# A change to a kernel

A Trainium2 kernel in raw Bass. Each change is traced through the code before it is run; then its result is given, and at the end why.

## The inputs

From the reference program:

~~~python
kernel_name = 'mk_conv_preact_d2_conv_nhwc256_51bfb6'
~~~

The reference program's inputs, by name, type and shape:

~~~text
x: float32 [2, 128, 256, 256]
L0_conv_w_in: float32 [768, 256]
L0_conv_b_in: float32 [768]
L0_conv_w_out: float32 [256, 256]
L0_conv_b_out: float32 [256]
L1_conv_w_f1: float32 [128, 128]
L1_conv_b_f1: float32 [128]
L1_conv_w_f2: float32 [64, 128]
L1_conv_b_f2: float32 [64]
L1_conv_w_v: float32 [128, 128]
L1_conv_b_v: float32 [128]
~~~

## The kernel

This version passes the check below. Parts that the changes do not touch are left out, as marked.

~~~python
import numpy as np
import concourse.bass as bass
from concourse import mybir
from contextlib import ExitStack
def preact_attention_warp_kernel(nc, x, w_in_t, b_in_cols, b_in_v, w_out_t, b_out_rows,
                                 w_f1_t, b_f1_col, w_f2_t, b_f2_rows, w_v_t, b_v_rows,
                                 grid_rows, unit_shift, row_pick, head_rows, half_sign, cell_bias, out):
    f32 = mybir.dt.float32
    i32 = mybir.dt.int32
    ALU = mybir.AluOpType
    ACT = mybir.ActivationFunctionType
    X = mybir.AxisListType.X
    ds = bass.ds
    B, T, F, C = x.shape
    P = 128
    NF, NC_ = F // P, C // P
    HEADS, BAND = 4, 16
    D = C // HEADS
    SCALE = float(D) ** -0.5
    WIN = P + 2 * BAND
# ... lines 21 to 24 left out
    H, W = F, C
    WH = 32
    CI = T // WH
    ENTRY = 4 * CI
    WW = 26
    NG = WH - WW
# ... lines 31 to 33 left out
    TR = 4
    TCH = H // TR
    UR, UC = 16, 32
    BR = P // UC
    UB = UR // BR
    TX = W // UC
    UNITS = (H // UR) * TX
    QR, QT = 20, 19
# ... lines 42 to 51 left out
    VR = 32
# ... lines 53 to 57 left out
    x1 = nc.dram_tensor("x1_scratch", [B, T, F, C], f32).ap()
    tables = [nc.dram_tensor(f"neighbour_table_{b}", [H * W * NG, ENTRY], f32).ap() for b in range(B)]
    windows = [nc.dram_tensor(f"window_table_{b}", [WW, XE, YE * CI], f32).ap() for b in range(B)]
    bf16 = mybir.dt.bfloat16
    ctx = ExitStack()
    with ctx:
        def sb(name, shape, dt=f32):
            return ctx.enter_context(nc.sbuf_tensor(name, shape, dt))
        def sem(name):
            return ctx.enter_context(nc.semaphore(name))
# ... lines 68 to 84 left out
        stats_space, rows_space, att_space, vrows_space, warp_space = (space(at) for at in (0, 0, 11264, 9216, 0))
        win = sb("win", [P, NC_, 3 * C])
        wout = sb("wout", [P, NC_, C])
        bqk = sb("bqk", [P, 6])
        bv_in = sb("bv_in", [P, C])
        bo = sb("bo", [P, C])
# ... lines 91 to 94 left out
        wv = sb("wv", [P, T])
        bv = sb("bv", [P, T])
        ident = sb("ident", [P, P])
        averager = sb("averager", [P, P])
        mask = sb("mask", [P, 2, WIN])
        grid = sb("grid", [P, UR * UC])
        shift = sb("shift", [P, UNITS])
# ... lines 102 to 111 left out
        tile_step = sb("tile_step", [P, UNITS // TX // 2])
        y_step = sb("y_step", [P, UNITS // TX])
        posw = sb("posw", [P, P])
        selector = sb("selector", [P, WW, P], bf16)
        rows_in = stats_space([P, 2, SR, C])
# ... lines 117 to 122 left out
        diag = sb("diag", [P, NC_, P])
        mean_c = [sb(f"mean_c{k}", [P, C]) for k in range(2)]
        rstd_c = [sb(f"rstd_c{k}", [P, C]) for k in range(2)]
        att_scale = sb("att_scale", [P, B, NC_])
        att_shift = sb("att_shift", [P, B, NC_])
        x_in = att_space([P, 2, NF, C])
        xn = att_space([P, NC_, F])
        qk = att_space([P, 4, F])
        v = att_space([P, 2, NF, C])
        sm = att_space([P, HEADS, 2, WIN])
        nmax = sb("nmax", [P, HEADS, 2])
        ex = att_space([P, HEADS, 2, WIN])
        esum = sb("esum", [P, HEADS, 2])
        rsum = sb("rsum", [P, HEADS, 2])
        PSTEP = F + WLO[1]
# ... lines 138 to 144 stand in the diff
        t_in0 = sb("t_in0", [P, W])
        t_u0 = sb("t_u0", [P, W + 1])
        entries = sb("entries", [P, TR, 2, NG * ENTRY])
        vrows = vrows_space([P, 2, 2, WW, VR, CI])
        w_in = sb("w_in", [P, 4, UR, UC])
        w_u = sb("w_u", [P, UR, UC])
        hmid = sb("hmid", [P, UB * P])
# ... lines 152 to 157 left out
        bias = sb("bias", [P, UNITS])
        x_off = sb("x_off", [1, TX, WW])
        y_off = sb("y_off", [1, UNITS // TX // 2, WW])
        x_off_i = sb("x_off_i", [1, TX, WW], i32)
        y_off_i = sb("y_off_i", [1, UNITS // TX // 2, WW], i32)
# ... lines 163 to 203 left out
        pair_bank = [ctx.enter_context(nc.psum_tensor(f"banks{k}", [P, 2, 512], f32)) for k in (0, 2, 4)]
        bank = [pair_bank[k // 2][:, k % 2, :] for k in range(6)]
        bank += [ctx.enter_context(nc.psum_tensor(f"bank{k}", [P, 512], f32)) for k in (6, 7)]
# ... lines 207 to 218 left out
        x_loaded = [sem(f"x_loaded{k}") for k in range(2)]
        xt_done = sem("xt_done")
        xn_ready = sem("xn_ready")
        qk_done = sem("qk_done")
        qk_ready = sem("qk_ready")
        v_done = sem("v_done")
        v_ready = sem("v_ready")
        scores_done = sem("scores_done")
        max_ready = sem("max_ready")
        exp_done = sem("exp_done")
        prob_ready = sem("prob_ready")
        pt_done = sem("pt_done")
        pt_ready = [sem("pt_ready_even"), sem("pt_ready_odd")]
# ... lines 232 to 237 stand in the diff
        t_loaded = [sem(f"t_loaded{k}") for k in range(2)]
        t0_loaded = sem("t0_loaded")
        t_u_ready = sem("t_u_ready")
        t_u0_ready = sem("t_u0_ready")
        value_done = sem("value_done")
        top_ready = sem("top_ready")
# ... lines 244 to 267 left out
        flag_ready = sem("flag_ready")
# ... lines 269 to 292 left out
        HIDDEN_AT, FLOW_AT, TRANSPOSES_AT, TURN_AT, COUNT_AT = 2, 3, 4, 6, STEPS_U - 1
        RELU_AT, HATS_AT = 3, STEPS_U - 2
        FINISH_AT = 7
        PREP_QUOTA = (2, 0, 0, 0, 1, 2, 2, 1, 3, 2, 3, 2, 2) + (0,) * (STEPS_U - 13)
        COMBINE_QUOTA = (1, 2, 2) + (0,) * (STEPS_U - 3)
        AGAIN = -(-YT // VR)
# ... lines 299 to 305 stand in the diff
            k, at = (3 + h % 2, z * WIN) if z < 3 else (5, h % 2 * WIN)
            return bank[k][:, at:at + WIN]
        def wait(eng, s, value):
            if not (isinstance(value, int) and value <= 0):
                eng.wait_ge(s, value)
        class Chain:
            def __init__(self, eng, s, base):
                self.eng, self.s, self.base, self.n = eng, s, base, 0
            def link(self, ins):
                self.n += 1
                ins.then_inc(self.s, 1)
                self.eng.wait_ge(self.s, self.base + self.n)
            def later(self, ins):
                self.n += 1
                ins.then_inc(self.s, 1)
                yield
                self.eng.wait_ge(self.s, self.base + self.n)
            def mark(self, ins):
                self.n += 1
                ins.then_inc(self.s, 1)
            def settle(self):
                yield
                self.eng.wait_ge(self.s, self.base + self.n)
        class Steps(Chain):
            def __init__(self, eng, s, base, begun):
                Chain.__init__(self, eng, s, base)
                self.begun = begun
            def link(self, ins):
                Chain.link(self, ins)
                self.eng.sem_inc(self.begun, 1)
        def schedule(eng, stats_body, stats_end, front, step, att_loads, table_begin, table_chunk,
                     table_end, warp_begin, warp_unit, warp_end):
            for b in range(B):
                stats_body(2 * b, 0)
                with eng.Fori(1, SCH // 2) as i:
                    stats_body(2 * b, i)
                stats_end(2 * b)
# ... lines 343 to 350 stand in the diff
                    stats_body(2 * b + 1, i)
                stats_end(2 * b + 1)
                table_begin(b)
                def group(g, par):
                    for j in range(JG):
                        table_chunk(b, g, par, j, 0), table_chunk(b, g, par, j, 1)
                for g in range(PEEL):
                    group(g, g % 2)
                if NGR - 2 > PEEL:
                    with eng.Fori(PEEL // 2, NGR // 2 - 1) as i:
                        group(2 * i, 0), group(2 * i + 1, 1)
                group(NGR - 2, 0), group(NGR - 1, 1)
                table_end(b)
                warp_begin(b)
                def warp_pairs(first, last=False):
                    for par in (0, 1):
                        for k in (0, 1):
                            warp_unit(b, first + par, par, k, last=last and par == 1 and k == 1)
                warp_pairs(0)
                with eng.Fori(1, PAIRS // 2 - 1) as i:
                    warp_pairs(2 * i)
                warp_pairs(PAIRS - 2, last=True)
                warp_end(b)
# ... lines 374 to 379 left out
        def begins(pair, k):
            return isinstance(pair, int) and pair == 0 and k == 0
# ... lines 382 to 388 left out
        def hats_y(k, part):
            lo, hi = HY_PARTS[part]
            return hy[:, k, lo * 2 * UB:hi * 2 * UB, :]
        def stats_source(s):
            src = (x if s % 2 == 0 else x1)[s // 2]
# ... lines 394 to 396 left out
        def _(sp):
            for dst, src in ((win, w_in_t.rearrange("(k p) o -> p k o", p=P)),
                             (wout, w_out_t.rearrange("(k p) o -> p k o", p=P)),
                             (bqk, b_in_cols), (bv_in, b_in_v), (bo, b_out_rows), (wf1, w_f1_t),
# ... lines 401 to 403 left out
                sp.dma_start(dst.ap(), src).then_inc(consts_loaded, 16)
            def stats_body(s, i):
                src = stats_source(s)
                if s % 2 and isinstance(i, int) and i == 0:
                    for k in range(2):
                        sp.wait_ge(x1_stored[k], 16 * (T // 2) * (s // 2 + 1))
                for k in range(2):
                    wait(sp, rows_read, s * SCH + 2 * i + k - 1)
                    sp.dma_start(rows_in[:, k], src[:, ds((2 * i + k) * SR, SR), :]).then_inc(rows_loaded[k], 16)
# ... lines 413 to 427 stand in the diff
                for k in range(2):
                    sp.wait_ge(x1_stored[k], 16 * (T // 2) * (b + 1))
                sp.wait_ge(rows_read, (2 * b + 2) * SCH)
                if b:
                    sp.wait_ge(t_u_ready, b * TCH)
                    sp.wait_ge(t_u0_ready, b)
                sp.dma_start(t_in0[:, :], x1[b, :, 0, :]).then_inc(t0_loaded, 16)
                load_t(b, 0, 0)
                load_t(b, 1, 1)
            def table_chunk(b, group, par, j, k):
                pair = JG * group + j
                c = 2 * pair + k
                if not (isinstance(c, int) and c + 2 >= TCH):
                    sp.wait_ge(t_u_ready, b * TCH + c + 1)
# ... lines 442 to 444 left out
            def store_windows(b, group, par):
                sp.wait_ge(vrows_ready, (b * (H // VR) + group + 1) * VR)
                for x0, q, np_ in ((0, 0, P), (P, 1, P), (W, 0, XW)):
                    for below in (0, H):
                        if below and not (isinstance(group, int) and group * VR < YT):
                            continue
                        rows = min(VR, YT - group * VR) if below else VR
                        dst = windows[b].rearrange("h x y -> x h y")[x0:x0 + np_, :, ds((group * VR + below) * CI, rows * CI)]
                        sp.dma_start(dst, vrows[0:np_, par, q].rearrange("p h y c -> p h (y c)")[:, :, 0:rows * CI]
                                     ).then_inc(vrows_stored[par], 16)
            def load_w(b, pair, par, k):
                ty, tx = tile_at(pair, k)
                sp.dma_start(w_in[:, 2 * par + k], x1[b, :, ds(ty * UR, UR), ds(tx * UC, UC)]
                             ).then_inc(w_loaded[2 * par + k], 16)
            def load_windows(b, pair, par, heads):
                cells = windows[b].rearrange("h x e -> (h x e)")
                last = ((WW - 1) * XE + W - 1) * YE * CI + (H - 1) * CI
                for h in heads:
                    _, at = nc.values_load_multi_w_load_instructions(window_at[0:1, par, h:h + 2], engines=[sp.engine],
                                                                     min_val=0, max_val=last)
                    for j in range(2):
                        span = cells[ds(at[j], ((XW - 1) * YE + QT + HR) * CI)]
                        both = bass.AP(span.tensor, span.offset, [[QT * CI, 2], [YE * CI, XW], [1, HR * CI]])
                        sp.dma_start(win_v[:, par, h + j, :], both).then_inc(v_loaded[par], 16)
            def store_tile(b, pair, k):
                ty, tx = tile_at(pair, k)
                sp.wait_ge(y_ready, b * UNITS + 2 * pair + k + 1)
                sp.dma_start(out[b, :, ds(ty * UR, UR), ds(tx * UC, UC)],
                             y_out[:, k].rearrange("p (r c) -> p r c", c=UC)).then_inc(y_stored[k], 16)
            def warp_begin(b):
                load_w(b, 0, 0, 0)
                load_w(b, 0, 0, 1)
                for k in range(2):
                    sp.wait_ge(vrows_stored[k], 16 * (b + 1) * N_VSTORES[k])
                sp.wait_ge(offsets_ready, b * PAIRS + 1)
                sp.sem_inc(windows_begun, 1)
                load_windows(b, 0, 0, range(0, WW, 2))
            def warp_unit(b, pair, par, k, last=False):
                more = not (isinstance(pair, int) and pair + 1 >= PAIRS)
                if more:
                    load_w(b, pair + 1, 1 - par, k)
                    if k == 0:
                        wait(sp, window_done, (b * UNITS + 2 * pair) * STEPS_U)
                        sp.sem_inc(windows_begun, 1)
                        sp.wait_ge(offsets_ready, b * PAIRS + pair + 2)
                        sp.sem_inc(windows_begun, 1)
                    load_windows(b, pair + 1, 1 - par, range(0, WW, 2)[k::2])
                if not begins(pair, k):
                    done, _, k_done = ahead(pair, par, k)
                    store_tile(b, done, k_done)
            def warp_end(b):
# ... lines 496 to 502 stand in the diff
                sp.wait_ge(x1_stored[k], 16 * (T // 2) * B)
            for k in range(TR):
                sp.wait_ge(table_stored[k], 16 * (H // TR) * B)
        @block.gpsimd
        def _(pool):
            chain = Chain(pool, pool_chain, 0)
# ... lines 509 to 513 left out
            for k in range(2):
                for sign in (1, -1):
                    chain.link(pool.affine_select(out=mask[:, k, :], in_=mask[:, k, :], compare_op=ALU.is_ge,
                                                  fill=MASKED, base=BAND + sign * (k * P - WLO[k]),
                                                  pattern=[[-sign, WIN]], channel_multiplier=sign))
            pool.memset(prob[:, :, :], 0.0).then_inc(consts_built, 1)
# ... lines 520 to 527 left out
            chain.link(pool.iota(tile_step[:, :], pattern=[[2 * UR, UNITS // TX // 2]], base=0, channel_multiplier=0,
                                 allow_small_or_imprecise_dtypes=True))
            chain.link(pool.iota(y_step[:, :], pattern=[[UR, UNITS // TX]], base=0, channel_multiplier=0,
                                 allow_small_or_imprecise_dtypes=True))
            chain.link(pool.memset(ones_col[:, :], 1.0))
            chain.link(pool.tensor_scalar(head_cells[:, :], head_cells[:, :], float(XE * YE), None, ALU.mult))
# ... lines 534 to 536 left out
            def floor_of(ch, dst, src, left):
                ch.link(pool.tensor_copy(fb_i[:, :, :], src))
                ch.link(pool.tensor_copy(dst, fb_i[:, :, :]))
                ch.link(pool.tensor_tensor(left, src, dst, ALU.subtract))
                ch.link(pool.tensor_scalar(fb_low[:, :, :], left, 0.0, None, ALU.is_lt))
                ch.link(pool.tensor_tensor(dst, dst, fb_low[:, :, :], ALU.subtract))
# ... lines 543 to 595 left out
            def unit(b, pair, k):
                m = b * UNITS + 2 * pair + k
                pool.wait_ge(idx_ready, m + 1)
                wait(pool, near_read, m - 1)
# ... lines 600 to 605 left out
                pool.wait_ge(flag_ready, m + 1)
# ... lines 607 to 626 left out
        def _(dve):
# ... lines 628 to 630 left out
            for g in range(P // WH):
                dve.tensor_scalar(posw[:, g * WH:(g + 1) * WH], both[:, :, 0 if g else 1], W / 2.0, None, ALU.mult)
            dve.tensor_tensor(selector[:, :, :], heads_of[:, :].unsqueeze(2).to_broadcast([P, WW, P]),
                              halves_of[:, :].unsqueeze(1).to_broadcast([P, WW, P]), ALU.mult)
            dve.tensor_scalar(head_off[:, :], head_cells[:, :], float(CI), None, ALU.mult).then_inc(grid_chain, 1)
            def stats_body(s, i):
# ... lines 637 to 641 left out
            def stats_end(s):
                ch = Chain(dve, stats_chain, s // 2 * sum(STATS_LINKS) + s % 2 * STATS_LINKS[0])
# ... lines 644 to 649 left out
                ch.link(dve.tensor_copy(g_mean[:, :], bank[1][:, 0:GROUPS]))
                ch.link(dve.tensor_tensor(spread[:, :], part_mean[:, :], g_mean[:, :], ALU.subtract))
                ch.link(dve.tensor_tensor(spread[:, :], spread[:, :], spread[:, :], ALU.mult))
                dve.tensor_tensor(spread[:, :], spread[:, :], part_mv[:, :, 1], ALU.add).then_inc(part_ready, 1)
                dve.wait_ge(averaged, 2 * s + 2)
                dve.tensor_scalar(g_rstd[:, :], bank[1][:, 0:GROUPS], EPS, None, ALU.add).then_inc(var_ready, 1)
                dve.wait_ge(std_ready, s + 1)
                ch.link(dve.reciprocal(g_rstd[:, :], g_rstd[:, :]))
                per_c = [P, GROUPS, GS]
                dve.tensor_copy(mean_c[s % 2][:, :].rearrange("p (g k) -> p g k", k=GS),
                                g_mean[:, :].unsqueeze(2).to_broadcast(per_c))
                last = dve.tensor_copy(rstd_c[s % 2][:, :].rearrange("p (g k) -> p g k", k=GS),
                                       g_rstd[:, :].unsqueeze(2).to_broadcast(per_c))
# ... lines 663 to 667 left out
                wide = [P, NC_, P]
                idb = ident[:, :].unsqueeze(1).to_broadcast(wide)
                ch.link(dve.tensor_tensor(diag[:, :, :], rstd_c[s % 2][:, :].rearrange("p (k q) -> p k q", q=P),
                                          idb, ALU.mult))
                ch.link(dve.tensor_reduce(att_scale[:, b, :], diag[:, :, :], X, ALU.add))
                ch.link(dve.tensor_tensor(diag[:, :, :], mean_c[s % 2][:, :].rearrange("p (k q) -> p k q", q=P),
                                          diag[:, :, :], ALU.mult))
                dve.tensor_reduce(att_shift[:, b, :], diag[:, :, :], X, ALU.add, negate=True
# ... lines 676 to 690 stand in the diff
                        ins = dve.scalar_tensor_tensor(sm[:, h, w, :], scores_of(h, w), SCALE, mask[:, w, :], ALU.mult, ALU.add)
# ... lines 692 to 715 stand in the diff
                return dve.tensor_tensor(dst, dst, rstd_c[s % 2][:, :].unsqueeze(1).to_broadcast(shape), ALU.mult)
            def table_begin(b):
                ch = Chain(dve, table_begin_chain, b * 2)
                dve.wait_ge(stats_ready, 2 * b + 2)
                dve.wait_ge(t0_loaded, 16 * (b + 1))
                if b:
                    dve.wait_ge(value_done, b * (H + 1))
                ch.link(dve.tensor_tensor(t_u0[:, 0:W], t_in0[:, :], mean_c[1][:, :], ALU.subtract))
                ch.link(dve.tensor_tensor(t_u0[:, 0:W], t_u0[:, 0:W], rstd_c[1][:, :], ALU.mult))
                dve.tensor_copy(t_u0[:, W:W + 1], t_u0[:, 0:1]).then_inc(t_u0_ready, 1)
                table_norm(b, 0, 0)
            def table_norm(b, pair, k):
                c = 2 * pair + k
                m = b * TCH + c
                ch = Chain(dve, table_chain, m * TABLE_LINKS)
                dve.wait_ge(t_loaded[k], 16 * (b * (TCH // 2) + pair + 1))
                wait(dve, value_done, b * (H + 1) + c * TR - TR)
                ch.link(normalise(ch, t_u[:, k, :, 0:W], t_in[:, k], 2 * b + 1, [P, TR, W]))
                dve.tensor_copy(t_u[:, k, :, W:W + 1], t_u[:, k, :, 0:1]).then_inc(t_u_ready, 1)
            def table_chunk(b, group, par, j, k):
                pair = JG * group + j
                c = 2 * pair + k
                if not (isinstance(c, int) and c + 1 >= TCH):
                    table_norm(b, pair + k, 1 - k)
                if b and isinstance(c, int) and c == 0:
                    dve.wait_ge(entry_ready, b * H)
                for r in range(TR):
                    row = c * TR + r
                    dve.wait_ge(value_done, b * (H + 1) + row + 1)
                    if j == 0 and k == 0 and r == 0:
                        wait(dve, vrows_stored[par], 16 * (b * N_VSTORES[par] + 3 * (group // 2) + 3 * (
                            min(group // 2, AGAINS[par]) if isinstance(group, int) else AGAINS[par])))
                    window_rows(r, par, (2 * j + k) * TR + r)
                    wait(dve, table_stored[r], 16 * (b * TCH + c))
                    table_top(r, r)
            def window_rows(k, par, slot):
                dve.tensor_tensor(vrows[:, par, :, :, slot, :],
                                  bank[2 + k][:, 0:2 * T].rearrange("p (q h c) -> p q h c", q=2, c=CI)[:, :, 0:WW, :],
                                  bv[:, 0:WW * CI].rearrange("p (h c) -> p h c", c=CI).unsqueeze(1)
                                  .to_broadcast([P, 2, WW, CI]), ALU.add).then_inc(vrows_ready, 1)
            def table_top(k, slot_bank):
                per = [P, 2, NG, CI]
                shift_by = bv[:, WW * CI:].rearrange("p (h c) -> p h c", c=CI).unsqueeze(1).to_broadcast(per)
                here = bank[2 + slot_bank][:, 0:2 * T].rearrange("p (q h c) -> p q h c", q=2, c=CI)[:, :, WW:, :]
                right = bank[2 + slot_bank][:, 2 * T:2 * T + 2 * NG * CI].rearrange("p (q h c) -> p q h c", q=2, c=CI)
                for s, src in enumerate((here, right)):
                    dst = entries[:, k].rearrange("p q (h e) -> p q h e", e=ENTRY)[:, :, :, s * CI:(s + 1) * CI]
                    last = dve.tensor_tensor(dst, src, shift_by, ALU.add)
# ... lines 764 to 772 left out
            def find_centres(b):
# ... lines 774 to 779 left out
                dve.tensor_tensor(w_u[:, :, :], w_u[:, :, :], rstd, ALU.mult).then_inc(mean_ready, 1)
                dve.wait_ge(hmid_ready, b * (UNITS + 1) + 1)
# ... lines 782 to 821 left out
            def prep(b, pair, par, k):
# ... lines 823 to 829 left out
                dve.tensor_tensor(w_u[:, :, :], w_u[:, :, :], rstd, ALU.mult).then_inc(w_u_ready, 1)
# ... lines 831 to 845 left out
                wait(dve, unit_fetched, m - 1)
# ... lines 847 to 866 left out
                wait(dve, prod_ready, (m - 1) * STEPS_U)
# ... lines 868 to 895 left out
            def take_count(m, k):
                dve.wait_ge(counted, m + 1)
                dve.tensor_copy(flag[0:1, k:k + 1], bank[6][0:1, 256:257]).then_inc(flag_ready, 1)
# ... lines 899 to 902 left out
            def finish(b, pair, par, k):
                m = b * UNITS + 2 * pair + k
                dve.wait_ge(warped_t, m + 1)
                wait(dve, y_stored[k], 16 * (b * PAIRS + pair))
# ... lines 907 to 912 left out
            def warp_unit(b, pair, par, k, last=False):
                m = b * UNITS + 2 * pair + k
                first = begins(pair, k)
# ... lines 916 to 918 left out
                def add_up(i):
                    dve.wait_ge(prod_ready, m * STEPS_U + i + 1)
                    dve.tensor_reduce(warped[:, k, :, 2 * i * CI:2 * (i + 1) * CI],
                                      prod[:, step_at(par, k, i) % 2].rearrange("p (u e y) -> p u e y", u=UB, y=QR),
                                      X, ALU.add).then_inc(reduced, 1)
                for i in range(STEPS_U):
                    for part in (0, 1):
                        if i == HY_PARTS[part][0]:
                            dve.wait_ge(hy_ready, 2 * m + part + 1)
                    dve.wait_ge(window_done, m * STEPS_U + i + 1)
                    wait(dve, reduced, m * STEPS_U + i - 1)
                    taps = window_bank(par, k, i)[:, :, :].rearrange("p b (q e) -> p (b q) e", e=SPOT)[:, :, 0:QR * CI]
                    dve.tensor_tensor(prod[:, step_at(par, k, i) % 2].rearrange("p (q c y) -> p q c y", c=CI, y=QR),
                                      taps.rearrange("p q (y c) -> p q c y", c=CI),
                                      hy[:, k, i * 2 * UB:(i + 1) * 2 * UB, :].unsqueeze(2)
                                      .to_broadcast([P, 2 * UB, CI, QR]), ALU.mult).then_inc(prod_ready, 1)
                    if i:
                        add_up(i - 1)
                    if i == 0:
                        take_count(m, k)
                        if k == 0 and not (isinstance(pair, int) and pair + 2 >= PAIRS):
# ... lines 940 to 945 left out
                    if i == FINISH_AT and not first:
# ... lines 947 to 950 left out
            def combine(b, pair, k):
                m = b * UNITS + 2 * pair + k
                dve.wait_ge(gathered[b][k], 16 * NGH * (pair + 1))
                dve.tensor_tensor(gprod[:, :, :].rearrange("p h (n c) -> p (h n) c", c=CI),
                                  near[:, k].rearrange("p u h (n c) -> p (u h n) c", c=CI),
                                  wts[:, k].rearrange("p u h y x -> p (u h y x)").unsqueeze(2)
                                  .to_broadcast([P, UB * NG * 4, CI]), ALU.mult).then_inc(near_read, 1)
                yield
                dve.wait_ge(near_read, m + 1)
                for u in range(UB):
                    last = dve.tensor_reduce(warped[:, k, u, WW * CI:],
                                             gprod[:, u * NG:(u + 1) * NG].rearrange("p h (n c) -> p h c n", c=CI),
                                             X, ALU.add)
# ... lines 964 to 967 left out
            schedule(dve, stats_body, stats_end, front, step, nothing, table_begin, table_chunk,
                     table_end, warp_begin, warp_unit, warp_end)
        @block.tensor
        def _(pe):
            pe.wait_ge(consts_loaded, N_LOADED)
            pe.wait_ge(consts_built, N_BUILT)
            def nothing(*a, **k):
                pass
            def stats_end(s):
                for k, src in enumerate((part_mean, spread)):
# ... lines 978 to 992 stand in the diff
                        for q in range(NF):
                            for c in range(NC_):
                                last = nc.tensor.matmul(bank[1][:, q * C:(q + 1) * C], xn[:, c, q * P:(q + 1) * P],
                                                        win[:, c, 2 * C:3 * C], start=(c == 0), stop=(c == NC_ - 1))
                        last.then_inc(v_done, 1)
                        pe.wait_ge(qk_ready, 4 * n + 2)
                    for c in range(NC_):
# ... lines 1000 to 1007 stand in the diff
                    if (h, w) == (3, 1):
                        pe.wait_ge(scores_done, 4 * n + 3)
                    ins = nc.tensor.matmul(scores_of(h, w), qk[lo:lo + D, h // 2, w * P:(w + 1) * P],
# ... lines 1011 to 1018 stand in the diff
                        pe.wait_ge(max_ready, (n + 1) * HEADS)
                    if h == 3:
                        pe.wait_ge(pt_ready[0], 2 * n + 1)
                    for w in range(2):
                        for j in range(2):
                            at = j * F + w * P
                            base = w * PSTEP - (WLO[w] if w else 0) + j * P
                            ins = nc.tensor.transpose(bank[3 + h % 3][:, at:at + P], prob[:, h, base:base + P],
                                                      ident[:, :])
                    ins.then_inc(pt_done, 1)
                pe.wait_ge(v_ready, n + (1 if last else 2))
                for h in range(HEADS):
                    pe.wait_ge(pt_ready[h % 2], 2 * n + h // 2 + 1)
                    lo = h % 2 * D
                    for j in range(2):
                        ins = nc.tensor.matmul(bank[1][lo:lo + D, h // 2 * F:(h // 2 + 1) * F],
                                               v[:, k, j, h * D:(h + 1) * D], pt[:, h, j, :],
# ... lines 1036 to 1047 stand in the diff
                                     start=True, stop=True)
                    at = 2 * T + q * NG * CI
                    ins = nc.tensor.matmul(bank[2 + k][:, at:at + NG * CI], rows[:, q * P + 1:(q + 1) * P + 1],
                                           wv[:, WW * CI:], start=True, stop=True)
                ins.then_inc(value_done, 1)
            def table_chunk(b, group, par, j, k):
                pair = JG * group + j
                c = 2 * pair + k
                pe.wait_ge(t_u_ready, b * TCH + c + 1)
                for r in range(TR):
                    wait(pe, top_ready, b * (H + 1) + c * TR + r - TR + 1)
# ... lines 1059 to 1063 left out
            def hidden(wait_for, value):
                pe.wait_ge(wait_for, value)
                nc.tensor.matmul(bank[6][:, :], wf1[:, :], w_u[:, :, :].rearrange("p r c -> p (r c)"),
                                 start=True, stop=True).then_inc(hmid_done, 1)
            def find_centres(b):
                if b:
                    pe.wait_ge(flag_ready, b * UNITS)
                hidden(mean_ready, 2 * b + 1)
                pe.wait_ge(mean_ready, 2 * b + 2)
                nc.tensor.matmul(bank[6][:, 0:2 * WH], mean_rep[:, :], wf2[:, :], start=True, stop=True
                                 ).then_inc(mean_done, 1)
            def hidden_layer(b, pair, k):
                m = b * UNITS + 2 * pair + k
                wait(pe, flag_ready, m)
                hidden(w_u_ready, m + 1)
            def flow(b, pair, k):
                m = b * UNITS + 2 * pair + k
                pe.wait_ge(hmid_ready, m + b + 2)
                nc.tensor.matmul(bank[6][:, :], posw[:, :], hmid[:, :], start=True, stop=True).then_inc(flow_done, 1)
            def turn(b, pair, k):
                m = b * UNITS + 2 * pair + k
                pe.wait_ge(rel_ready, m + 1)
                pe.sem_inc(turn_begun, 1)
                for u in range(UB):
                    ins = nc.tensor.transpose(bank[6][:, u * 2 * WH:(u + 1) * 2 * WH], rel_rows[0:2 * WH, u * P:(u + 1) * P],
                                              ident[0:2 * WH, 0:2 * WH])
                ins.then_inc(turned, 1)
# ... lines 1091 to 1095 left out
            def transposes(b, pair, k):
# ... lines 1097 to 1100 left out
                for u in range(UB):
                    ins = nc.tensor.transpose(bank[7][:, u * P:(u + 1) * P],
                                              warped[:, k, u, :], ident[:, :])
                ins.then_inc(warped_t, 1)
            def x_part(b, pair, k, i):
# ... lines 1106 to 1108 left out
                wait(pe, xrep_read, m * STEPS_U + i)
                for j in (0, 1):
                    ins = nc.tensor.matmul(bank[j][:, :], selector[:, 2 * i + j, :], parts_of[:, k, :],
                                           start=True, stop=True)
                ins.then_inc(xrep_done, 1)
            def window_part(m, par, k, i):
                pe.wait_ge(hx_ready, m * STEPS_U + i + 1)
                wait(pe, prod_ready, m * STEPS_U + i - 1)
                hats, dst = hats_of(par, k, i), window_bank(par, k, i)
                for j in (0, 1):
                    for u in range(UB):
                        row, at = (k * UR + u * BR) * CI, (u % 2 * 2 + j) * SPOT
                        ins = nc.tensor.matmul(dst[:, u // 2, at:at + QR * CI], hats[:, j, u * P:(u + 1) * P],
                                               win_v[:, par, 2 * i + j, row:row + QR * CI], start=True, stop=True)
                ins.then_inc(window_done, 1)
# ... lines 1124 to 1131 left out
            def warp_unit(b, pair, par, k, last=False):
                m = b * UNITS + 2 * pair + k
                first = begins(pair, k)
                then, _, k_then = after(pair, par, k)
                for i in range(STEPS_U):
# ... lines 1137 to 1147 left out
                    if i == TRANSPOSES_AT and not first:
# ... lines 1149 to 1156 left out
            schedule(pe, nothing, stats_end, front, step, nothing, nothing, table_chunk, table_end,
                     warp_begin, warp_unit, warp_end)
        @block.scalar
        def _(act):
            act.wait_ge(consts_loaded, N_LOADED)
            def nothing(*a, **k):
                pass
            def stats_end(s):
                act.wait_ge(var_ready, s + 1)
                nc.scalar.activation(g_rstd[:, :], g_rstd[:, :], ACT.Sqrt).then_inc(std_ready, 1)
            def normalise(b, t):
                n = b * T + t
                act.wait_ge(xt_done, n + 1)
                wait(act, v_done, n)
                wait(act, qk_done, 4 * n)
# ... lines 1172 to 1189 stand in the diff
                    ins = nc.scalar.activation(ex[:, h, w, :], sm[:, h, w, :], ACT.Exp, bias=nmax[:, h, w:w + 1],
                                               scale=1.0, accum_out=esum[:, h, w:w + 1])
                ins.then_inc(exp_done, 1)
            def step(b, pair, k, last=False):
                t = 2 * pair + k
# ... lines 1195 to 1210 stand in the diff
            def lower(b, row, k):
                act.wait_ge(top_ready, b * (H + 1) + row + 1)
                src = entries[:, k].rearrange("p q (h e) -> p (q h) e", e=ENTRY)[:, :, 0:2 * CI]
                dst = entries[:, (k - 1) % TR].rearrange("p q (h e) -> p (q h) e", e=ENTRY)[:, :, 2 * CI:]
                nc.scalar.copy(dst, src).then_inc(entry_ready, 1)
                act.wait_ge(entry_ready, b * H + row)
                at = tables[b].rearrange("(y q p h) e -> y p q (h e)", y=H, p=P, h=NG)
                act.dma_start(at[row - 1], entries[:, (k - 1) % TR]).then_inc(table_stored[(k - 1) % TR], 16)
            def table_chunk(b, group, par, j, k):
                pair = JG * group + j
                c = 2 * pair + k
                for r in range(TR):
                    if r or not (isinstance(c, int) and c == 0):
# ... lines 1224 to 1228 left out
            def relu_hidden(n):
                act.wait_ge(hmid_done, n)
                nc.scalar.activation(hmid[:, :], bank[6][:, :], ACT.Relu, bias=bf1[:, 0:1], scale=1.0
                                     ).then_inc(hmid_ready, 1)
            def y_abs(b, pair, k, part):
                m = b * UNITS + 2 * pair + k
                act.wait_ge(hy_diff, 2 * m + part + 1)
                both = hats_y(k, part).rearrange("p e y -> p (e y)")
                nc.scalar.activation(both, both, ACT.Abs).then_inc(hy_chain, 1)
            def y_relu(b, pair, k, part):
                m = b * UNITS + 2 * pair + k
                act.wait_ge(hy_chain, 2 * m + part + 1)
                both = hats_y(k, part).rearrange("p e y -> p (e y)")
                nc.scalar.activation(both, both, ACT.Relu, bias=1.0, scale=-1.0).then_inc(hy_ready, 1)
            def warp_begin(b):
                relu_hidden(b * (UNITS + 1) + 1)
                act.wait_ge(mean_ready, 2 * b + 2)
                relu_hidden(b * (UNITS + 1) + 2)
                for i in range(LEAD):
                    hats_x(b, 0, 0, 0, i)
                for part in (0, 1):
                    y_abs(b, 0, 0, part)
                for part in (0, 1):
                    y_relu(b, 0, 0, part)
            def hats_x(b, pair, par, k, i):
                m = b * UNITS + 2 * pair + k
                n = m * STEPS_U + i
                act.wait_ge(xrep_done, n + 1)
                wait(act, window_done, n - SLOTS + 1)
# ... lines 1258 to 1266 left out
            def warp_unit(b, pair, par, k, last=False):
# ... lines 1268 to 1281 left out
                if last:
                    act.wait_ge(xrep_read, (b + 1) * UNITS * STEPS_U)
# ... lines 1284 to 1298 left out
    pair, k = unit // 2, unit % 2
# ... lines 1300 to 1331 left out
    P = 128
# ... lines 1333 to 1355 left out
~~~

## The check

Each version is built for the chip and then run in the instruction-level simulator with its race detector on. The run must end, and the outputs must be finite and agree with the reference within bounds. A version can fail by a data race, a semaphore race, a deadlock, NaN or inf, wrong values, a read of memory that it has not written, or a refusal by the build. The simulator fills memory that was never written with NaN and refuses most reads of bytes that still belong to an earlier tile.

## Change 1, to the kernel above

~~~diff
--- before.py
+++ after.py
@@ -138,7 +138,7 @@
         prob = sb("prob", [P, HEADS, 2 * PSTEP])
         pt = att_space([P, HEADS, 2, F])
         att_t = att_space([P, NC_, F])
-        x_bo = att_space([P, NF, C])
+        x_bo = att_space([P, 2, NF, C])
         x1_out = att_space([P, 2, NF, C])
         t_in = rows_space([P, 2, TR, W])
         t_u = rows_space([P, 2, TR, W + 1])
@@ -232,6 +232,7 @@
         att_done = sem("att_done")
         att_ready = sem("att_ready")
         y_done = sem("y_done")
+        x_bo_ready = sem("x_bo_ready")
         x1_ready = sem("x1_ready")
         x1_stored = [sem(f"x1_stored{k}") for k in range(2)]
         att_chain = sem("att_chain")
@@ -299,7 +300,7 @@
         PEEL = AGAIN + AGAIN % 2
         AGAINS = [-(-AGAIN // 2), AGAIN // 2]
         N_VSTORES = [3 * (H // VR // 2) + 3 * n for n in AGAINS]
-        ATT_LINKS, TABLE_LINKS, PREP_LINKS, STATS_LINKS = 9, 2, 22, (9, 5)
+        ATT_LINKS, TABLE_LINKS, PREP_LINKS, STATS_LINKS = 8, 2, 22, (9, 5)
         REFETCH_LINKS = 38 * UB
         def scores_of(h, w):
             z = h // 2 * 2 + w
@@ -343,8 +344,9 @@
                 att_loads(b)
                 front(b, 0, 0)
                 step(b, 0, 0), step(b, 0, 1)
-                with eng.Fori(1, T // 2 - 1) as i:
+                with eng.Fori(1, T // 2 - 2) as i:
                     step(b, i, 0), step(b, i, 1)
+                step(b, T // 2 - 2, 0), step(b, T // 2 - 2, 1)
                 step(b, T // 2 - 1, 0), step(b, T // 2 - 1, 1, last=True)
                 stats_body(2 * b + 1, 0)
                 with eng.Fori(1, SCH // 2) as i:
@@ -413,15 +415,27 @@
             def load_x(b, t, k):
                 sp.dma_start(x_in[:, k], x[b, t].rearrange("(q p) c -> p q c", p=P)).then_inc(x_loaded[k], 16)
             def att_loads(b):
-                wait(sp, x1_ready, b * T)
+                wait(sp, x_bo_ready, b * T)
+                wait(sp, xt_done, b * T)
                 load_x(b, 0, 0)
                 load_x(b, 1, 1)
+            def load_next(b, t, k):
+                sp.wait_ge(x_bo_ready, b * T + t - 1)
+                sp.wait_ge(xt_done, b * T + t - 1)
+                load_x(b, t, k)
+            def front(b, pair, k):
+                load_next(b, 2, 0)
+            def store_x1(b, t, k):
+                sp.wait_ge(x1_ready, b * T + t + 1)
+                sp.dma_start(x1[b, t].rearrange("(q p) c -> p q c", p=P), x1_out[:, k]).then_inc(x1_stored[k], 16)
             def step(b, pair, k, last=False):
                 t = 2 * pair + k
-                sp.wait_ge(x1_ready, b * T + t + 1)
-                sp.dma_start(x1[b, t].rearrange("(q p) c -> p q c", p=P), x1_out[:, k]).then_inc(x1_stored[k], 16)
-                if not (isinstance(t, int) and t + 2 >= T):
-                    load_x(b, t + 2, k)
+                if not (isinstance(t, int) and t == 0):
+                    store_x1(b, t - 1, 1 - k)
+                if not (isinstance(t, int) and t + 3 >= T):
+                    load_next(b, t + 3, 1 - k)
+                if last:
+                    store_x1(b, t, k)
             def load_t(b, c, k):
                 sp.dma_start(t_in[:, k], x1[b, :, ds(c * TR, TR), :]).then_inc(t_loaded[k], 16)
             def table_begin(b):
@@ -496,7 +510,7 @@
                 store_tile(b, PAIRS - 1, 1)
             def nothing(*a, **k):
                 pass
-            schedule(sp, stats_body, nothing, nothing, step, att_loads, table_begin, table_chunk,
+            schedule(sp, stats_body, nothing, front, step, att_loads, table_begin, table_chunk,
                      nothing, warp_begin, warp_unit, warp_end)
             for k in range(2):
                 sp.wait_ge(y_stored[k], 16 * (UNITS // 2) * B)
@@ -676,15 +690,37 @@
                                   ).then_inc(stats_ready, 1)
             def nothing(*a, **k):
                 pass
-            def front(b, pair, k):
-                t = 2 * pair + k
+            def add_v_bias(b, t, k):
                 dve.wait_ge(v_done, b * T + t + 1)
                 dve.tensor_tensor(v[:, k], bank[1][:, :].rearrange("p (q c) -> p q c", q=NF),
                                   bv_in[:, :].unsqueeze(1).to_broadcast([P, NF, C]), ALU.add
                                   ).then_inc(v_ready, 1)
+            def add_out_bias(b, t, pair, k):
+                dve.wait_ge(x_loaded[k], 16 * (b * (T // 2) + pair + 1))
+                wait(dve, x1_ready, b * T + t - 1)
+                dve.tensor_tensor(x_bo[:, k], x_in[:, k], bo[:, :].unsqueeze(1).to_broadcast([P, NF, C]), ALU.add
+                                  ).then_inc(x_bo_ready, 1)
+            def residual(b, t, pair, k):
+                n = b * T + t
+                dve.wait_ge(y_done, n + 1)
+                dve.wait_ge(x_bo_ready, n + 1)
+                wait(dve, x1_stored[k], 16 * (b * (T // 2) + pair))
+                dve.tensor_tensor(x1_out[:, k], bank[0][:, :].rearrange("p (q c) -> p q c", q=NF), x_bo[:, k],
+                                  ALU.add).then_inc(x1_ready, 1)
+            def front(b, pair, k):
+                add_out_bias(b, 0, 0, 0)
+                add_v_bias(b, 0, 0)
+                add_out_bias(b, 1, 0, 1)
             def step(b, pair, k, last=False):
-                n = b * T + 2 * pair + k
+                t = 2 * pair + k
+                n = b * T + t
                 ch = Chain(dve, att_chain, n * ATT_LINKS)
+                def probability(h):
+                    dve.wait_ge(exp_done, n * HEADS + h + 1)
+                    ch.link(dve.reciprocal(rsum[:, h, :], esum[:, h, :]))
+                    dst = prob[:, h, :].rearrange("p (w k) -> p w k", w=2)[:, :, 0:WIN]
+                    dve.tensor_tensor(dst, ex[:, h], rsum[:, h, :].unsqueeze(2).to_broadcast([P, 2, WIN]), ALU.mult
+                                      ).then_inc(prob_ready, 1)
                 for h in range(HEADS):
                     dve.wait_ge(scores_done, 4 * n + (1, 2, 4, 4)[h])
                     for w in range(2):
@@ -692,24 +728,20 @@
                     ch.link(ins)
                     dve.tensor_reduce(nmax[:, h, :], sm[:, h], X, ALU.max, negate=True).then_inc(max_ready, 1)
                 for h in range(HEADS):
-                    dve.wait_ge(exp_done, n * HEADS + h + 1)
-                    ch.link(dve.reciprocal(rsum[:, h, :], esum[:, h, :]))
-                    dst = prob[:, h, :].rearrange("p (w k) -> p w k", w=2)[:, :, 0:WIN]
-                    dve.tensor_tensor(dst, ex[:, h], rsum[:, h, :].unsqueeze(2).to_broadcast([P, 2, WIN]), ALU.mult
-                                      ).then_inc(prob_ready, 1)
+                    probability(h)
+                first = isinstance(t, int) and t == 0
+                if not first:
+                    residual(b, t - 1, pair - (1 - k), 1 - k)
                 if not last:
-                    front(b, pair + k, 1 - k)
-                dve.wait_ge(x_loaded[k], 16 * (b * (T // 2) + pair + 1))
-                ch.link(dve.tensor_tensor(x_bo[:, :, :], x_in[:, k], bo[:, :].unsqueeze(1).to_broadcast([P, NF, C]),
-                                          ALU.add))
+                    add_v_bias(b, t + 1, 1 - k)
+                    if not first:
+                        add_out_bias(b, t + 1, pair + k, 1 - k)
                 for h in (1, 3):
                     dve.wait_ge(pt_done, n * HEADS + h + 1)
                     dve.tensor_copy(pt[:, h].rearrange("p j i -> p (j i)"), bank[3 + h % 3][:, :]
                                     ).then_inc(pt_ready[1], 1)
-                dve.wait_ge(y_done, n + 1)
-                wait(dve, x1_stored[k], 16 * (b * (T // 2) + pair))
-                dve.tensor_tensor(x1_out[:, k], bank[0][:, :].rearrange("p (q c) -> p q c", q=NF), x_bo[:, :, :],
-                                  ALU.add).then_inc(x1_ready, 1)
+                if last:
+                    residual(b, t, pair, k)
                 assert ch.n == ATT_LINKS
             def normalise(ch, dst, src, s, shape):
                 ch.link(dve.tensor_tensor(dst, src, mean_c[s % 2][:, :].unsqueeze(1).to_broadcast(shape), ALU.subtract))
@@ -978,15 +1010,19 @@
                     pe.wait_ge(part_ready, 2 * s + k + 1)
                     nc.tensor.matmul(bank[1][:, 0:GROUPS], averager[:, :], src[:, :], start=True, stop=True
                                      ).then_inc(averaged, 1)
-            def front(b, pair, k):
-                n = b * T + 2 * pair + k
+            def turn_x(b, t, pair, k):
+                n = b * T + t
                 pe.wait_ge(x_loaded[k], 16 * (b * (T // 2) + pair + 1))
-                wait(pe, x1_ready, n - 1)
+                wait(pe, xn_ready, NC_ * n)
+                if b and isinstance(t, int) and t == 0:
+                    pe.wait_ge(flag_ready, b * UNITS)
                 for c in range(NC_):
                     for q in range(NF):
-                        last = nc.tensor.transpose(bank[0][:, c * F + q * P:c * F + (q + 1) * P],
+                        last = nc.tensor.transpose(bank[6][:, c * F + q * P:c * F + (q + 1) * P],
                                                    x_in[:, k, q, c * P:(c + 1) * P], ident[:, :])
                 last.then_inc(xt_done, 1)
+            def project(b, t, k):
+                n = b * T + t
                 pe.wait_ge(xn_ready, NC_ * (n + 1))
                 for j in range(4):
                     if j == 2:
@@ -1000,8 +1036,22 @@
                         last = nc.tensor.matmul(bank[2][:, j % 2 * F:(j % 2 + 1) * F], win[:, c, j * P:(j + 1) * P],
                                                 xn[:, c, :], start=(c == 0), stop=(c == NC_ - 1))
                     last.then_inc(qk_done, 1)
+            def project_out(b, t):
+                n = b * T + t
+                pe.wait_ge(att_ready, 2 * (n + 1))
+                wait(pe, x1_ready, n)
+                for q in range(NF):
+                    for c in range(NC_):
+                        ins = nc.tensor.matmul(bank[0][:, q * C:(q + 1) * C], att_t[:, c, q * P:(q + 1) * P],
+                                               wout[:, c, :], start=(c == 0), stop=(c == NC_ - 1))
+                ins.then_inc(y_done, 1)
+            def front(b, pair, k):
+                turn_x(b, 0, 0, 0)
+                project(b, 0, 0)
+                turn_x(b, 1, 0, 1)
             def step(b, pair, k, last=False):
-                n = b * T + 2 * pair + k
+                t = 2 * pair + k
+                n = b * T + t
                 pe.wait_ge(qk_ready, 4 * (n + 1))
                 for h, w in ((0, 0), (1, 0), (0, 1), (1, 1), (2, 0), (3, 0), (2, 1), (3, 1)):
                     lo = h % 2 * D
@@ -1011,8 +1061,12 @@
                                            qk[lo:lo + D, 2 + h // 2, WLO[w]:WLO[w] + WIN], start=True, stop=True)
                     if h >= 2:
                         ins.then_inc(scores_done, 1)
+                if not (isinstance(t, int) and t == 0):
+                    project_out(b, t - 1)
                 if not last:
-                    front(b, pair + k, 1 - k)
+                    project(b, t + 1, 1 - k)
+                if not (isinstance(t, int) and t + 2 >= T):
+                    turn_x(b, t + 2, pair + 1, k)
                 for h in range(HEADS):
                     pe.wait_ge(prob_ready, n * HEADS + h + 1)
                     if h == 0:
@@ -1036,12 +1090,8 @@
                                                start=(j == 0), stop=(j == 1))
                     if h % 2:
                         ins.then_inc(att_done, 1)
-                pe.wait_ge(att_ready, 2 * (n + 1))
-                for q in range(NF):
-                    for c in range(NC_):
-                        ins = nc.tensor.matmul(bank[0][:, q * C:(q + 1) * C], att_t[:, c, q * P:(q + 1) * P],
-                                               wout[:, c, :], start=(c == 0), stop=(c == NC_ - 1))
-                ins.then_inc(y_done, 1)
+                if last:
+                    project_out(b, t)
             def values(rows, k):
                 for q in range(2):
                     nc.tensor.matmul(bank[2 + k][:, q * T:(q + 1) * T], rows[:, q * P:(q + 1) * P], wv[:, :],
@@ -1172,18 +1222,20 @@
                 if isinstance(t, int) and t == 0:
                     act.wait_ge(stats_ready, 2 * b + 1)
                 for c in range(NC_):
-                    nc.scalar.activation(xn[:, c, :], bank[0][:, c * F:(c + 1) * F], ACT.Identity,
+                    nc.scalar.activation(xn[:, c, :], bank[6][:, c * F:(c + 1) * F], ACT.Identity,
                                          bias=att_shift[:, b, c:c + 1], scale=att_scale[:, b, c:c + 1]
                                          ).then_inc(xn_ready, 1)
-            def biases(b, t):
+            def biases(b, t, part):
                 n = b * T + t
-                for j in range(4):
-                    act.wait_ge(qk_done, 4 * n + j // 2 * 2 + 2)
+                for j in (2 * part, 2 * part + 1):
+                    act.wait_ge(qk_done, 4 * n + 2 * part + 2)
                     nc.scalar.activation(qk[:, j, :], bank[2][:, j % 2 * F:(j % 2 + 1) * F], ACT.Identity,
                                          bias=bqk[:, j:j + 1], scale=1.0).then_inc(qk_ready, 1)
             def front(b, pair, k):
-                normalise(b, 2 * pair + k)
-                biases(b, 2 * pair + k)
+                normalise(b, 0)
+                biases(b, 0, 0)
+                biases(b, 0, 1)
+                normalise(b, 1)
             def exps(n, h):
                 act.wait_ge(max_ready, n * HEADS + h + 1)
                 for w in range(2):
@@ -1195,16 +1247,18 @@
                 n = b * T + t
                 exps(n, 0)
                 exps(n, 1)
+                exps(n, 2)
                 if not last:
-                    normalise(b, t + 1)
-                exps(n, 2)
+                    biases(b, t + 1, 0)
                 exps(n, 3)
                 if not last:
-                    biases(b, t + 1)
+                    biases(b, t + 1, 1)
                 for h in (0, 2):
                     act.wait_ge(pt_done, n * HEADS + h + 1)
                     nc.scalar.copy(pt[:, h].rearrange("p j i -> p (j i)"), bank[3 + h % 3][:, :]
                                    ).then_inc(pt_ready[0], 1)
+                if not (isinstance(t, int) and t + 2 >= T):
+                    normalise(b, t + 2)
                 act.wait_ge(att_done, 2 * n + 2)
                 for c in range(NC_):
                     nc.scalar.copy(att_t[:, c, :], bank[1][:, c * F:(c + 1) * F]).then_inc(att_ready, 1)
~~~

### Trace

1. The hunks, in order.
- `x_bo` gains a slot dimension, `[P, 2, NF, C]`, in the att space; semaphore `x_bo_ready` is new; `ATT_LINKS` goes from 9 to 8.
- The schedule's attention loop ends one pair earlier, and pair T//2-2 is unrolled.
- SP: loads are gated on `x_bo_ready` and `xt_done`; `front` loads tile 2; `step` stores tile t-1 and loads tile t+3.
- DVE: `front` becomes `add_v_bias` (bank 1 to `v`), and `add_out_bias` (`x_in` to `x_bo`) and `residual` (bank 0 to `x1_out`) are taken out of `step`, the last one step late.
- PE: `front` is split into `turn_x` (bank 6 instead of 0) and `project` (banks 1 and 2), and `project_out` (bank 0, one step late) is taken out of `step`.
- ACT: `normalise` reads bank 6 and runs two tiles ahead, tile 1 already in `front`; `biases` is in two parts.

2. Is the link count right? DVE `step` links once per head in the score loop and once per head in `probability`: 4 + 4 = 8. The old ninth link was the `x_bo` add, now counted on `x_bo_ready`. `assert ch.n == ATT_LINKS` holds.

3. Loads into `x_in`, two slots. Tile 2 goes to slot 0 and waits `x_bo_ready` and `xt_done` at b*T+1, so DVE and PE have both finished tile 0. `load_next(b, 3, 1)` waits for 2, so tile 1 is finished. In the middle, step t loads t+3 into slot 1-k after t+2 increments, which cover tile t+1, the former holder of that slot. On the last trips, t+3 >= T stops loading at t = T-3; that is why pair T//2-2 is unrolled, making `t` an int there. No slot is overwritten early.

4. Does the order deadlock? At step n, PE needs for `project_out(n-1)` the `att_ready` count 2n from the preceding ACT step and x1 of tile n-2, whose `residual` runs in DVE step n-1 after `project_out(n-2)`. `project(n+1)` needs `normalise(n+1)`, issued at the end of ACT step n-1, or in `front` when n=0. `turn_x(n+2)` precedes the prob transposes, and ACT's `normalise(n+2)` comes after the pt copies. ACT's `biases(t+1, 0)` waits for `project(t+1)`, which depends on no exponential of tile n. DVE's `residual(t-1)` waits for `y_done` n, issued by PE before it waits on `prob_ready`. No cycle shows in the steady trip. At the end, `project_out(T-1)` and `residual(T-1)` run under `last` on both sides, and SP stores T-2 and then T-1.

5. Bank 6. `turn_x(n)` waits `xn_ready` at NC_*n, so ACT has read the previous tile. The step into batch 1 waits `flag_ready` at b*UNITS, the last count copied from bank 6. The warp's first use of bank 6 in a batch is a PE matmul behind `project` of the last tile, which has waited `xn_ready` for the attention reads. That access is ordered.

6. Bank 0 and `x_bo`. `project_out(n)` waits `x1_ready` n, so tile n-1's `residual` has read bank 0. `add_out_bias(t)` waits `x1_ready` b*T+t-1, meaning tile t-2 has left slot k. `residual` waits `x_bo_ready` n+1. These are closed by their own waits.

7. `xn`, `qk`, bank 2. `normalise(n)` waits `v_done` n and `qk_done` 4n, so every reader of the old `xn` is complete. `biases(n+1)` waits on `qk_done` increments that follow the scores of n on PE; the TensorE page says matmuls complete in program order. `project(n+1)` starts on bank 2 after `qk_ready` 4(n+1), waited at the top of the step. Clean.

8. Bank 1 holds the v product, then the attention output. `project(n+1)` writes it at `j == 2`: `matmul(bank[1][:, q * C:(q + 1) * C], ...)`. Which waits protect the earlier readers?
- Middle trip, n=5: the `att` product of tile 4 is read by ACT; `project_out(4)` has waited `att_ready` 10. The v product of tile 5 is read by `add_v_bias(5)`; PE step 4 waited `pe.wait_ge(v_ready, n + (1 if last else 2))`, that is 6. Both are ordered.
- First trip, b=0, n=0: no previous step of the batch waited for `v_ready` 1. `project_out` is skipped because t is the int 0. So what orders DVE's read of bank 1 in `add_v_bias(b, 0, 0)` before `project(b, 1, 1)` writes bank 1?

9. Following PE from v of tile 0 to v of tile 1, every wait in the printed code:
- `qk_ready` 2 in `project(0)`: ACT, fed by `qk_done`.
- `turn_x(1)`: `x_loaded[1]` 16 from SP, `xn_ready` NC_ from ACT.
- `step(0)`: `qk_ready` 4; `scores_done` 3, which is PE's own.
- `project(1)`: `xn_ready` 2*NC_ from ACT `normalise(1)`, then `j = 0, 1`, then the v matmuls.

ACT's `front` waits on `xt_done`, `v_done`, `qk_done` and `stats_ready` 2b+1; the last is a DVE increment made before `front`. SP's tile 1 load, from `att_loads`, waits for nothing from this batch's `front`. Thus no path passes through `v_ready` or any later DVE instruction. PE waits for `v_ready` 2 only after this write, ahead of the attention products.

10. Was there a hidden order before? In the removed ACT order, `normalise(b, t + 1)` followed `exps(n, 0)` and `exps(n, 1)`, which wait `max_ready`; DVE raises that in `step(0)`, after its v add. `xn_ready` for tile 1 therefore carried the order. `normalise(b, 1)` now sits in ACT `front`, before any `max_ready` wait, and that chain is gone. Could an unprinted line restore it? The lines of `project` from its `def` to the end are all printed between the hunk and its context, and the score loop's printed wait is on PE's own semaphore. Nothing does.

11. The result is a DVE read of bank 1 by `add_v_bias(b, 0, 0)` and a TensorE write to the same whole bank with no order between them, in each batch. The PSUM page says such accesses must be semaphore-guarded by bank and quadrant, and that the hardware does not arbitrate. The DVE add will often finish in time, since PE has projections, transposes and scores in between, but no semaphore says so.

12. Weighing. Link counts, loads, banks 0, 2 and 6 and the progress of the engines hold on the printed lines. The growth of `x_bo` is small, and the att space's limit is in left-out lines. The one fault is the unordered pair on bank 1 at the first step of a batch, independent of schedule for a detector that follows semaphores. The forecast is a data race between PE's v projection of tile 1 and DVE's bias add of tile 0.

Verdict before the run: it fails with a data race (chance of passing: 10 in 100).

### Result

The version failed with a data race.

~~~text
PsumBankConflict: PSUM bank conflict (core 0): PE WRITE(banks0) and the earlier DVE READ(banks0) both use PSUM bank 1, partitions 0-31, and nothing orders them: the earlier instruction is DVE instruction #565 and engine PE is only synchronized with DVE instructions through #563.
Prior Instruction I-16499 : DVE TensorTensor wait:S[v_done]>=1 out=[dt.float32@space_set+13824:[[23552, 128], [1, 512]]] in=[dt.float32@banks0_set+512:[[1024, 128], [1, 512]], dt.float32@bv_in_set:[[256, 128], [0, 2], [1, 256]]] op=AluOpType.add  update:S[v_ready]++1
Current Instruction I-26919 :  PE Matmult out=[dt.float32@banks0_set+512:[[1024, 128], [1, 256]]] in=[dt.float32@win_set+512:[[1536, 128], [1, 256]], dt.float32@space_set+12288:[[23552, 128], [1, 128]]] start_tensor_calc=True stop_tensor_calc=False tile_size=(128, 128) tile_position=(0, 0) 
~~~

## Trying a fix

Steps 8 to 11 found this fault. The read of bank 1 with `wait:S[v_done]>=1` and `S[v_ready]++1` (I-16499, DVE instruction #565) is `add_v_bias(b, 0, 0)`; the matmul I-26919 is the v product of `project(b, 1, 1)`. PE is synchronized with DVE only through #563, so that product needs a wait on `v_ready`.

~~~diff
--- before.py
+++ after.py
@@ -1027,4 +1027,5 @@
                 for j in range(4):
                     if j == 2:
+                        wait(pe, v_ready, n)
                         for q in range(NF):
                             for c in range(NC_):
~~~

Before the v product of tile n, `v_ready` at n means DVE has read bank 1 for tile n-1. The next `v_ready` increment needs the `v_done` that follows this wait, so the count cannot race. DVE's add needs nothing that PE issues later, so no cycle arises; in later steps the wait is already met. A second fault hidden by the first remains possible, above all where the enlarged `x_bo`, now written earlier, shares space with `vrows` in batch 1. Chance of passing: 82 in 100.

The patched version passed the check.

The run confirms that the wait on `v_ready` closes the race and that no second fault showed; the patched version was not run on a chip. The patch cures the fault and keeps the whole change. It orders the v product of tile 1 after DVE's first v add in each batch, which is the pair that raced; in later steps the wait is already met. The forecast's concern about `vrows` rested partly on left-out lines, and the check found nothing there.

## Why change 1 failed

The PSUM page requires a PE write and a VectorE access of one bank and quadrant to be ordered by a semaphore, since the hardware does not arbitrate; an overlap raises an error with bad data. Before the change, ACT's `max_ready` waits came ahead of `normalise(b, t + 1)` and carried that order. A chip run that overlapped the two would be harmed; whether timing makes them overlap is not run.

The trace in hindsight. Steps 8 to 10 decided it, and they hold: PE's waits were followed from one v product to the next, and the old chain through `max_ready` was shown to be gone.

One clause of step 4 is false: `project(t+1)` as a whole does depend on exponentials of tile n, because its `j == 2` branch waits for `qk_ready` from `biases(t+1, 0)`, which ACT issues after `exps(n, 2)`. The `j = 0, 1` part, which is all that `biases(t+1, 0)` waits for, is free of them, so the finding of no deadlock stands.

Step 5 leaned partly on the warp's later use of bank 6, and some of those lines are left out. The patched version differs from the failing one by one wait and passed, so the check found no fault in banks 0, 2 and 6, the loads or the progress of the engines.

To carry over. When a software pipeline moves one engine's work earlier or into a prologue, list which orders its old place carried for other engines through its semaphores, and trace the first trip for each PSUM bank that is reused.
